# A change to a kernel

A Trainium2 kernel in raw Bass. Each change is traced through the code before it is run; then its result is given, and at the end why.

## The inputs

From the reference program:

~~~python
kernel_name = 'mk_xattn_seq_d4_seqx_r8_403a2b'
~~~

The reference program's inputs, by name, type and shape:

~~~text
x: float32 [4, 256, 256]
ctx_1024: float32 [4, 256, 128]
pos_1xS: int32 [1, 256]
mask_BxS2_bk0: bool [4, 256]
mask_BxS_ik0: int32 [4, 256]
L0_xattn_ln_q_g: float32 [256]
L0_xattn_ln_q_b: float32 [256]
L0_xattn_Wq: float32 [256, 1024]
L0_xattn_Wkv: float32 [128, 2048]
L0_xattn_Wo: float32 [1024, 256]
L0_xattn_attn_gate: float32 [1]
L0_xattn_ln_ff_g: float32 [256]
L0_xattn_ln_ff_b: float32 [256]
L0_xattn_W1: float32 [256, 1024]
L0_xattn_W2: float32 [1024, 256]
L0_xattn_ff_gate: float32 [1]
L1_xattn_ln_in_w: float32 [256]
L1_xattn_ln_post_attn_w: float32 [256]
L1_xattn_ln_post_cross_w: float32 [256]
L1_xattn_v_qkv: float32 [256, 768]
L1_xattn_l_qkv: float32 [256, 768]
L1_xattn_v_dense: float32 [256, 256]
L1_xattn_l_dense: float32 [256, 256]
L1_xattn_cq_w: float32 [256, 128]
L1_xattn_ckv_w: float32 [128, 256]
L1_xattn_cdense_w: float32 [128, 256]
L1_xattn_v_gate: float32 [256, 688]
L1_xattn_v_up: float32 [256, 688]
L1_xattn_v_down: float32 [688, 256]
L1_xattn_l_gate: float32 [256, 688]
L1_xattn_l_up: float32 [256, 688]
L1_xattn_l_down: float32 [688, 256]
L2_xattn_W_mem: float32 [256, 128]
L2_xattn_W_gate: float32 [256, 512]
L2_xattn_b_gate: float32 [256]
L2_xattn_norm_w: float32 [256]
L3_xattn_ln_q_g: float32 [256]
L3_xattn_ln_q_b: float32 [256]
L3_xattn_Wq: float32 [256, 1024]
L3_xattn_Wkv: float32 [128, 2048]
L3_xattn_Wo: float32 [1024, 256]
L3_xattn_attn_gate: float32 [1]
L3_xattn_ln_ff_g: float32 [256]
L3_xattn_ln_ff_b: float32 [256]
L3_xattn_W1: float32 [256, 1024]
L3_xattn_W2: float32 [1024, 256]
L3_xattn_ff_gate: float32 [1]
~~~

## The kernel

This version passes the check below. Parts that the changes do not touch are left out, as marked.

~~~python
from contextlib import ExitStack
import numpy as np
import concourse.bass as bass
from concourse import mybir
# ... lines 5 to 10 stand in the diff
AX_X = mybir.AxisListType.X
P = 128
B, T, D = 4, 256, 256
TT, KD = T // P, D // P
DC = 128
SLOTS = 2
ITERS = B // SLOTS
H = 16
# ... lines 19 to 21 left out
SD = D // H
CD = DC // H
MLP = 688
MT = -(-MLP // P)
MLAST = MLP - (MT - 1) * P
NEG = 1.0e30
# ... lines 28 to 34 stand in the diff
PHASES = {0: "x", 1: "self", 2: "cross", 3: "mem", 4: "x"}
def schedule():
    matrix, vector = [], []
    def step(kind, phase, s, i=0):
        if kind not in NO_BANK:
            matrix.append((kind, phase, s, i))
        if kind in ("out", "ff2"):
            matrix.append((kind + "_rest", phase, s, i))
        vector.append((kind, phase, s, i))
    def run(kind, phase, s, n, first=0):
        for i in range(first, n):
            step(kind, phase, s, i)
    def each(kind, phase, n=1):
# ... lines 48 to 53 stand in the diff
            if i == len(items):
                for f in filler:
# ... lines 56 to 60 left out
            if 0 <= i - LAG_D < len(items):
                step("divide", *items[i - LAG_D])
            if 0 <= i - LAG_T < len(items):
                step("probsT", *items[i - LAG_T])
            o = i - LAG_O
# ... lines 66 to 71 stand in the diff
    def onward(last, last_phase, phase, filler=()):
        step(last, last_phase, 0)
# ... lines 74 to 86 left out
    def feed_forward(phase, filler=()):
# ... lines 88 to 111 left out
    tiles = [(s, t) for s in range(SLOTS) for t in range(TT)]
# ... lines 113 to 159 left out
def head_of(phase, i):
    kind = PHASES[phase]
    if kind == "self":
        return 8 * (i // 8) + 2 * (i % 4) + i % 8 // 4
    if kind == "cross":
        return 4 * (i % 4) + i // 4
    return i
def values_bank(phase, s, b):
    per = {"x": 1, "self": 2, "cross": 4, "mem": 1}[PHASES[phase]]
# ... lines 169 to 171 left out
):
    matrix_order, vector_order = schedule()
    unit, fills = {}, {}
    turns, uses, filled_before = {r: 0 for r in RINGS}, [0] * BANKS, [0] * BANKS
    for kind, phase, s, i in matrix_order:
        if kind in NO_BANK:
# ... lines 178 to 183 stand in the diff
                continue
        first, banks = RINGS[ring]
        b = first + turns[ring] % banks
        turns[ring] += 1
        unit[key] = (b, uses[b])
# ... lines 189 to 193 left out
    for order in (matrix_order, vector_order):
        seen = {}
        for step in order:
            seen[step[0]] = seen.get(step[0], 0) + 1
            assert nth.setdefault(step, seen[step[0]]) == seen[step[0]]
# ... lines 199 to 205 stand in the diff
                assert top[0] <= nc.sbuf_usable_end, (name, top[0])
            tensor = nc.alloc_sbuf_tensor_at(name, list(shape), dtype, offset=offset)
            return tensor.ap() if hasattr(tensor, "ap") else tensor
        def region(size):
            at = top[0]
            top[0] += size
            assert top[0] <= nc.sbuf_usable_end, top[0]
            return at
        KB = 1024
# ... lines 215 to 226 left out
        w_cdense = place("w_cdense", [P, D])
        w_gate = place("w_gate", [P, 2 * KD, D])
# ... lines 229 to 234 stand in the diff
        half = place("half", [P, TT])
        gates = place("gates", [P, 4])
        gates_raw = place("gates_raw", [P, 4])
        fusion_rows = place("fusion_rows", [P, 2, D])
        expert = place("expert", [P, SLOTS, 2, T])
        media = place("media", [P, SLOTS, T])
        media_raw = place("media_raw", [P, SLOTS, T], U8)
        x, h, hT, ctxT, kmem, vmem = [], [], [], [], [], []
        qT, kT, v, g_act, qs, ks, qc, kc, vs, vc, sg, acts, slot_at = ([] for _ in range(13))
        for s in range(SLOTS):
# ... lines 245 to 259 left out
            kc.append(place(f"kc{s}", [P, 4, T]))
            vs.append(place(f"vs{s}", [P, TT, H, 32], at=big + 16 * KB))
            vc.append(place(f"vc{s}", [P, TT, H, 32], at=big + 20 * KB))
# ... lines 263 to 269 stand in the diff
        probsT = place("probsT", [P, PTS, 2 * T], at=probsT_at)
        negmax = place("negmax", [P, SMALL, TT])
        sums = place("sums", [P, SMALL, TT])
        rsum = place("rsum", [P, SMALL, TT])
        stats = place("stats", [P, SLOTS, TT, 6])
# ... lines 275 to 283 stand in the diff
        pos_f = place("pos_f", [P, T], at=probsT_at + KB)
        pos_n = place("pos_n", [P, T], at=probsT_at + 2 * KB)
        onehot = place("onehot", [P, TT, T], at=probsT_at + 3 * KB)
# ... lines 287 to 289 left out
        mctx = [place(f"mctx{s}", [P, TT, D], at=qT_at[s]) for s in range(SLOTS)]
        mz = [place(f"mz{s}", [P, TT, D], at=qT_at[s] + 2 * KB) for s in range(SLOTS)]
        mg = [place(f"mg{s}", [P, TT, D], at=qT_at[s] + 4 * KB) for s in range(SLOTS)]
        bank = [ctx.enter_context(nc.psum_tensor(f"bank{i}", [P, 512], F32)) for i in range(8)]
        def sem(name):
            return ctx.enter_context(nc.semaphore(name))
        filled = [sem(f"bank{i}_filled") for i in range(8)]
        drained = [sem(f"bank{i}_drained") for i in range(8)]
        negmax_ready = sem("negmax_ready")
        exp_ready = sem("exp_ready")
        probs_ready = sem("probs_ready")
        sums_inverted = sem("sums_inverted")
        values_done = sem("values_done")
        h_ready = sem("h_ready")
        var_ready = sem("var_ready")
        rstd_ready = sem("rstd_ready")
        stack_ready = sem("stack_ready")
        split_ready = sem("split_ready")
        silu_ready = sem("silu_ready")
        acts_ready = sem("acts_ready")
# ... lines 310 to 315 stand in the diff
        mlp_loaded = sem("mlp_loaded")
        ff3_loaded = sem("ff3_loaded")
# ... lines 318 to 324 stand in the diff
        ident_loaded = sem("ident_loaded")
        ctx_loaded = sem("ctx_loaded")
# ... lines 327 to 336 left out
        late_loaded = sem("late_loaded")
        setup_pe = sem("setup_pe")
        setup_dve = sem("setup_dve")
# ... lines 340 to 346 stand in the diff
        def wait_filled(eng, key):
            eng.wait_ge(filled[unit[key][0]], fills[key])
        def wait_drained(eng, key):
            b, n = unit[key]
            eng.wait_ge(drained[b], n + 1)
        def wait_free(pe, key):
# ... lines 353 to 359 stand in the diff
            return nth[("scores", phase, s, hd)] - 1
# ... lines 361 to 373 stand in the diff
        split_no = {step: n + 1 for n, step in enumerate(st for st in vector_order if st[0] == "ksplit")}
        root_no = {step: n + 1 for n, step in enumerate(st for st in vector_order if st[0] in ("stats", "fuse"))}
        block = ctx.enter_context(nc.Block())
        @block.sync
        def _(sp):
            def load_attention(layer, done):
                sp.dma_start(w_kv[:, 0:INNER], xw[layer]["Wkv"][:, 0:INNER]).then_inc(done[0], 16)
                sp.dma_start(w_kv[:, INNER:], xw[layer]["Wkv"][:, INNER:]).then_inc(done[1], 16)
                sp.dma_start(w_q[:, :, :], xw[layer]["Wq"].rearrange("(k p) n -> p k n", p=P)).then_inc(done[2], 16)
                sp.dma_start(w_o[:, :, :], xw[layer]["Wo"].rearrange("(k p) n -> p k n", p=P)).then_inc(done[3], 16)
            def load_ff(layer, done):
                sp.dma_start(w_1[:, :, :], xw[layer]["W1"].rearrange("(k p) n -> p k n", p=P)).then_inc(done, 16)
# ... lines 386 to 438 left out
        def _(pe):
# ... lines 440 to 446 left out
            last.then_inc(setup_pe, 1)
            pe.wait_ge(ident_loaded, 16)
# ... lines 449 to 459 stand in the diff
                    if hd % 4 == 0:
                        wait_drained(pe, ("qproj", phase, s, hd // 4))
                        wait_drained(pe, ("kproj", phase, s, hd // 4))
                elif hd == 0:
                    for u in range(2 * TT):
                        wait_drained(pe, ("stackT", phase, s, u))
# ... lines 466 to 472 stand in the diff
                        elif kind == "self":
                            n = (t + 1) * P
                            q, k, j, r, rows = qs[s], ks[s], (hd + a) // 4, 32 * ((hd + a) % 4), SD
                        else:
                            q, k, j, r, rows = qc[s], kc[s], (hd + a) // 4, 32 * ((hd + a) % 4), CD
                        last = mm(bank_of(key)[:, t * T:t * T + n], q[r:r + rows, j, tok(t)], k[r:r + rows, j, 0:n],
                                  start=True, stop=True, tile_position=(r, 0))
                        if t == TT - 1:
                            last.then_inc(filled[unit[key][0]], 1)
            def scores(phase, s, hd):
                if PHASES[phase] != "mem":
# ... lines 484 to 491 stand in the diff
                for t in range(TT):
                    for k in range(KD):
# ... lines 494 to 516 stand in the diff
                key, opens, closes = values_bank(phase, s, b)
                if opens:
                    wait_free(pe, key)
                O = bank_of(key)
                heads = [0] if kind == "mem" else [4 * b + a for a in range(4)]
                if b == 0:
                    if kind == "x":
                        for u in range(4):
                            wait_drained(pe, ("vproj", phase, s, u))
# ... lines 526 to 528 left out
                    elif kind == "cross":
                        wait_drained(pe, ("ckv", 2, s, 0))
# ... lines 531 to 537 stand in the diff
                        for k in range(TT):
                            last = mm(O[:, t * D:(t + 1) * D], pt[:, k, t * P:(t + 1) * P], vmem[s][:, k, :],
# ... lines 540 to 564 stand in the diff
                for cols, terms in pieces:
                    rows = terms[0][0].shape[-1]
                    for n, (stationary, moving) in enumerate(terms):
                        last = mm(bank_of(key)[0:rows, cols], stationary, moving,
                                  start=(n == 0), stop=(n == len(terms) - 1))
                last.then_inc(filled[unit[key][0]], 1)
            def most_and_rest(step, terms):
# ... lines 572 to 582 left out
                if rest:
                    last.then_inc(filled[unit[key][0]], 1)
            def turn(key, tiles):
                wait_free(pe, key)
                for n, tile in enumerate(tiles):
                    last = tr(bank_of(key)[:, n * P:(n + 1) * P], tile, ident[:, :])
                last.then_inc(filled[unit[key][0]], 1)
            with pe.Fori(0, ITERS) as it:
                for step in matrix_order:
                    kind, phase, s, i = step
                    if kind == "scores":
                        if step == ("scores", 1, 0, 0):
                            pe.wait_ge(late_loaded, 16 * LATE_DMAS)
# ... lines 596 to 601 stand in the diff
                        if s == 0:
                            pe.wait_ge(ctx_loaded, it * (16 * SLOTS) + 16 * SLOTS)
                        turn(step, [ctx_in_sb[s][:, t, 0:DC] for t in range(TT)])
                    elif kind == "hT":
                        if phase == 3:
                            wait_drained(pe, ("down", 5, s, 0))
                            src = x[s]
# ... lines 609 to 654 left out
                    elif kind == "qk":
                        if i == 0:
                            wait_drained(pe, ("hT", 1, s, 0))
                            if s == 0:
                                pe.wait_ge(l1_loaded, 16 * L1_DMAS)
# ... lines 660 to 664 left out
                    elif kind == "stackT":
                        if phase == 1:
# ... lines 667 to 674 stand in the diff
                                wait_drained(pe, ("cq", 2, s, 0))
                            elif t == 0:
                                pe.wait_ge(split_ready, split_no[("ksplit", 2, s, 0)])
                            tmp = qc_tmp[s] if which else kc_tmp[:, s]
                            tiles = [tmp[:, t, j, :, :] for j in range(4)]
                        turn(step, tiles)
                    elif kind in ("out", "out_rest") and phase == 1:
                        if kind == "out":
                            for g in range(2):
                                wait_drained(pe, ("O", 1, s, g))
# ... lines 685 to 725 left out
        def _(act):
            def copy(dst, src, scale=1.0):
                return nc.scalar.activation(dst, src, ACT.Copy, scale=scale)
# ... lines 729 to 738 left out
            with act.Fori(0, ITERS) as it:
                for step in vector_order:
# ... lines 741 to 778 left out
                    elif kind == "stackT":
# ... lines 780 to 783 left out
                        else:
                            t = i % TT
                            dst = (kc if i < TT else qc)[s][:, :, t * P:(t + 1) * P]
                        copy(dst, block4).then_inc(free, 1)
                    elif kind == "mem":
                        copy((kmem, vmem)[i][s][:, :, :], src[:, :].rearrange("p (k t) -> p k t", k=2),
                             (float(D) ** -0.5, 1.0)[i]).then_inc(free, 1)
                    elif kind == "gateup":
# ... lines 792 to 820 stand in the diff
                act.drain().then_inc(engines_done, 1)
                act.wait_ge(iteration_open, it + 1)
        @block.gpsimd
        def _(pool):
            def by_k(w):
# ... lines 826 to 831 stand in the diff
            for e, w in enumerate(("v_qkv", "l_qkv")):
                pool.dma_start(w_qkv[:, e, :, :], by_k(l1[w])).then_inc(l1_loaded, 16)
            for e, w in enumerate(("v_dense", "l_dense")):
# ... lines 835 to 839 left out
            with pool.Fori(0, ITERS) as it:
                for step in vector_order:
                    kind, phase, s, i = step
                    if kind in ("stats", "fuse"):
                        pool.wait_ge(var_ready, root_no[step])
                        nc.gpsimd.tensor_tensor(rstd[:, s, :], ms[:, s, :], half[:, :], ALU.pow).then_inc(rstd_ready, 1)
                    elif kind == "values" and phase == 0 and i == 3:
# ... lines 847 to 852 stand in the diff
        def _(dve):
            steps = [0]
            def then(ins):
                steps[0] += 1
                ins.then_inc(dve_step, 1)
                dve.wait_ge(dve_step, steps[0])
# ... lines 859 to 890 left out
            with dve.Fori(0, ITERS) as it:
# ... lines 892 to 898 left out
                for step in vector_order:
# ... lines 900 to 925 left out
                    elif kind == "hT" and phase in (1, 5):
                        wait_filled(dve, step)
                        for k in range(KD):
                            c, cols = GAIN[phase] + k, slice(k * T, (k + 1) * T)
                            for e in range(2):
                                last = stt(out=hT[s][:, e, k, :], in0=src[:, cols], scalar=gains[:, c:c + 1],
# ... lines 932 to 970 stand in the diff
                        if not closes:
                            continue
                        dve.wait_ge(values_done, nth[step])
                        O = bank_of(key)
# ... lines 975 to 990 stand in the diff
                        wait_filled(dve, step)
# ... lines 992 to 994 left out
                        if kind == "ff2" or what == "x":
                            g = {0: 0, 6: 1, 4: 2, 10: 3}[phase]
                            stt(out=x[s][:, :, :], in0=delta, scalar=gates[:, g:g + 1], in1=x[s][:, :, :],
                                op0=ALU.mult, op1=ALU.add).then_inc(free, 1)
                        else:
                            tt(x[s][:, :, :], delta, x[s][:, :, :], ALU.add).then_inc(free, 1)
                    elif kind == "rotary":
# ... lines 1002 to 1006 left out
                        if n >= 2:
                            wait_filled(dve, ("stackT", 1, (n - 2) // TT, 2 * ((n - 2) % TT) + 1))
                        if n:
                            dve.wait_ge(stack_ready, n)
# ... lines 1011 to 1013 left out
                        tt(rot_b[:, :, :, 0:half_d], src[:, :, :, half_d:SD],
                           sin[:, :, :, 0:half_d].to_broadcast([P, 2, H, half_d]), ALU.mult)
                        ins = tt(rot_b[:, :, :, half_d:SD], src[:, :, :, 0:half_d],
# ... lines 1017 to 1033 stand in the diff
                        for c in range(4):
                            for t in range(TT):
                                heads = vc[s][:, t, :, :].rearrange("p (a c) d -> p a c d", c=4)
                                vals = both[:, t, 1, :, :].rearrange("p (a c) d -> p a c d", c=4)
                                last = copy(heads[:, :, c, CD * c:CD * c + CD], vals[:, :, c, :])
                        last.then_inc(drained[unit[ckv][0]], 1)
# ... lines 1040 to 1074 left out
_GAINS = [f"L{n}_xattn_{g}" for n in (0, 3) for g in ("ln_q_g", "ln_q_b", "ln_ff_g", "ln_ff_b")]
# ... lines 1076 to 1079 left out
    causal = np.zeros((P, 2 * P), f)
# ... lines 1081 to 1084 left out
    rows = np.concatenate([cos, cos, -sin, sin], -1)
    rot = np.concatenate([rows * f(-float(SD) ** -0.5), rows], -1).astype(f)
    ones = np.zeros((6, 32), f)
# ... lines 1088 to 1091 left out
    ones = np.tile(ones.reshape(1, -1), (P, 1))
# ... lines 1093 to 1102 left out
        return nc.dram_tensor(name, a.shape, mybir.dt.from_np(a.dtype), kind="ExternalInput").ap()
# ... lines 1104 to 1106 left out
    media = feed("media_mask", inputs["mask_BxS2_bk0"])
    expert = feed("expert_mask", inputs["mask_BxS_ik0"])
# ... lines 1109 to 1111 left out
    columns = [np.asarray(inputs[k]).reshape(KD, P).T for k in _GAINS]
# ... lines 1113 to 1115 left out
    consts = {k: feed(f"const_{k}", a) for k, a in _constants().items()}
# ... lines 1117 to 1120 left out
~~~

## The check

Each version is built for the chip and then run in the instruction-level simulator with its race detector on. The run must end, and the outputs must be finite and agree with the reference within bounds. A version can fail by a data race, a semaphore race, a deadlock, NaN or inf, wrong values, a read of memory that it has not written, or a refusal by the build. The simulator fills memory that was never written with NaN and refuses most reads of bytes that still belong to an earlier tile.

## Change 1, to the kernel above

~~~diff
--- before.py
+++ after.py
@@ -5,6 +5,7 @@
 F32 = mybir.dt.float32
 F32R = mybir.dt.float32r
 I32 = mybir.dt.int32
+BF16 = mybir.dt.bfloat16
 U8 = mybir.dt.uint8
 ALU = mybir.AluOpType
 ACT = mybir.ActivationFunctionType
@@ -28,7 +29,7 @@
 BIG = 3.0e38
 LN_EPS, RMS_EPS = 1e-5, 1e-6
 BANKS = 8
-RINGS = {"scores": (0, 5), "probsT": (5, 2), "values": (7, 1), "others": (5, 3)}
+RINGS = {"scores": (0, 5), "probsT": (5, 2), "values": (7, 1), "others": (5, 3), "flips": (0, 7)}
 TOGETHER = {"x": 2, "self": 4, "cross": 4}
 PROBS, PTS, SMALL, MASKED = 6, 8, 8, 2
 LAG_D, LAG_T, LAG_O = 2, 5, 7
@@ -48,6 +49,9 @@
         for s in range(SLOTS):
             run(kind, phase, s, n)
     def attention(phase, heads, filler=()):
+        if PHASES[phase] in ("self", "cross"):
+            flipped_attention(phase)
+            return
         items = [(phase, s, h) for s in range(SLOTS) for h in range(heads)]
         batch = min(4, heads)
         for i in range(len(items) + LAG_O):
@@ -66,6 +70,19 @@
             if 0 <= o < len(items) and o % batch == batch - 1:
                 phase, s, h = items[o]
                 step("values", phase, s, h // batch)
+    def flipped_attention(phase):
+        groups = [(s, j) for s in range(SLOTS) for j in range(4)]
+        for g in range(len(groups) + 2):
+            if 0 <= g - 1 < len(groups):
+                step("again", phase, *groups[g - 1])
+            if g < len(groups):
+                s, j = groups[g]
+                run("scores", phase, s, 4 * j + 4, 4 * j)
+            if g >= 2:
+                step("values", phase, *groups[g - 2])
+            if 0 <= g - 1 < len(groups):
+                s, j = groups[g - 1]
+                run("flipped", phase, s, 4 * j + 4, 4 * j)
     def norm(phase, s):
         step("stats", phase, s)
         step("norm", phase, s)
@@ -178,6 +195,8 @@
             continue
         key = (kind, phase, s, i)
         ring = kind if kind in RINGS else "others"
+        if kind in ("scores", "again", "flipped") and PHASES[phase] in ("self", "cross"):
+            ring = "flips"
         if kind == "values":
             key, opens, _ = values_bank(phase, s, i)
             if not opens:
@@ -199,7 +218,7 @@
     with ExitStack() as ctx:
         top = [-(-nc.sbuf_base // 64) * 64]
         def place(name, shape, dtype=F32, at=None):
-            size = int(np.prod(shape[1:])) * (1 if dtype == U8 else 4)
+            size = int(np.prod(shape[1:])) * {U8: 1, BF16: 2}.get(dtype, 4)
             offset = top[0] if at is None else at
             if at is None:
                 top[0] += -(-size // 64) * 64
@@ -229,6 +248,9 @@
         w_memT = place("w_memT", [P, D])
         ident = place("ident", [P, P])
         causal = place("causal", [P, 2 * P])
+        causal_half = place("causal_half", [P, P], BF16)
+        ident_half = place("ident_half", [P, 2, P], BF16)
+        ones = place("ones", [P, 6, 32])
         iota = place("iota", [P, TT])
         gains = place("gains", [P, 22])
         rot = place("rot", [P, TT, 2, 2, SD])
@@ -263,7 +285,8 @@
             sg.append(place(f"sg{s}", [P, MT, T], at=big))
             acts.append(place(f"acts{s}", [P, 2, MT, T], at=big + 6 * KB))
         ctx_in_sb = [h[s] for s in range(SLOTS)]
-        masked = place("masked", [P, MASKED, TT, T])
+        masked_at = region(MASKED * TT * T * 4)
+        masked = place("masked", [P, MASKED, TT, T], at=masked_at)
         probs_at = region(PROBS * TT * T * 4)
         probs = place("probs", [P, PROBS, TT, T], at=probs_at)
         probsT_at = region(PTS * 2 * T * 4)
@@ -275,9 +298,10 @@
         mv = place("mv", [P, SLOTS, TT, 2])
         ms = place("ms", [P, SLOTS, TT])
         rstd = place("rstd", [P, SLOTS, TT])
-        qk_tmp = place("qk_tmp", [P, 2, 2, H, 32], at=probsT_at)
-        rot_a = place("rot_a", [P, 2, H, SD], at=probs_at)
-        rot_b = place("rot_b", [P, 2, H, SD], at=probs_at + 2 * KB)
+        q_tok = place("q_tok", [P, SLOTS, TT, H, 32], at=probs_at)
+        k_tok = place("k_tok", [P, 2, H, 32], at=probs_at + 8 * KB)
+        rot_a = place("rot_a", [P, 2, H, SD], at=masked_at)
+        rot_b = place("rot_b", [P, 2, H, SD], at=masked_at + 2 * KB)
         kc_tmp = place("kc_tmp", [P, SLOTS, TT, 4, 4, 32], at=probsT_at + 8 * KB)
         qc_tmp = [place(f"qc_tmp{s}", [P, TT, 4, 4, 32], at=slot_at[s] + 8 * KB) for s in range(SLOTS)]
         pos_raw = place("pos_raw", [P, T], I32, at=probsT_at)
@@ -310,6 +334,7 @@
         mgate_ready = sem("mgate_ready")
         vs_zeroed = sem("vs_zeroed")
         vc_zeroed = sem("vc_zeroed")
+        halves_ready = sem("halves_ready")
         dve_step = sem("dve_step")
         ff0_loaded = sem("ff0_loaded")
         attn3_loaded = sem("attn3_loaded")
@@ -318,7 +343,7 @@
         engines_done = sem("engines_done")
         per_iteration = [s.num for s in (
             *filled, *drained, negmax_ready, exp_ready, probs_ready, sums_inverted, values_done, h_ready, var_ready,
-            rstd_ready, stack_ready, split_ready, silu_ready, acts_ready, mgate_ready, vs_zeroed, vc_zeroed, dve_step,
+            rstd_ready, stack_ready, split_ready, silu_ready, acts_ready, mgate_ready, vs_zeroed, vc_zeroed, halves_ready, dve_step,
             ff0_loaded, attn3_loaded, mlp_loaded, ff3_loaded, engines_done)]
         assert per_iteration == list(range(per_iteration[0], per_iteration[0] + len(per_iteration)))
         iteration_open = sem("iteration_open")
@@ -340,7 +365,7 @@
         setup_act = sem("setup_act")
         setup_pool = sem("setup_pool")
         setup_step = sem("setup_step")
-        ATTN_DMAS, FF_DMAS, MLP_DMAS, L1_DMAS, LATE_DMAS = 4, 2, 4 + 2 * 2, 6, 4
+        ATTN_DMAS, FF_DMAS, MLP_DMAS, L1_DMAS, LATE_DMAS = 4, 2, 4 + 2 * 2, 6, 5
         GAIN = {0: 0, 6: 4, 4: 8, 10: 12, 1: 16, 5: 18, 2: 20}
         def bank_of(key):
             return bank[unit[key][0]]
@@ -353,7 +378,7 @@
             b, n = unit[key]
             if n:
                 pe.wait_ge(drained[b], n)
-        unit_kinds_act = {"ctxT", "kproj", "vproj", "qproj", "ff1", "v", "stackT", "mem", "gateup", "mctxT"}
+        unit_kinds_act = {"ctxT", "kproj", "vproj", "qproj", "ff1", "v", "stackT", "mem", "gateup", "mctxT", "again", "flipped"}
         def heads_of(phase):
             return 1 if PHASES[phase] == "mem" else H
         def head_no(phase, s, hd):
@@ -361,13 +386,15 @@
         def by_no():
             return {head_no(p_, s_, i_): (p_, s_, i_) for k_, p_, s_, i_ in vector_order if k_ == "scores"}
         head_at = by_no()
-        what_at = [PHASES[head_at[n][0]] for n in range(len(head_at))]
-        divided = [what_at[n] in ("x", "self", "cross") for n in range(len(head_at))]
-        summed = [divided[n] or what_at[n] == "mem" for n in range(len(head_at))]
-        def divided_no(n):
-            return sum(divided[:n + 1])
-        def inverted_no(n):
-            return sum(summed[:n + 1])
+        by_rows = [head_at[n] for n in range(len(head_at)) if PHASES[head_at[n][0]] in ("x", "mem")]
+        row_no = {at: m for m, at in enumerate(by_rows)}
+        def divided_no(m):
+            return sum(PHASES[at[0]] == "x" for at in by_rows[:m + 1])
+        def wait_inverted(eng, m):
+            if PHASES[by_rows[m][0]] == "x":
+                eng.wait_ge(sums_inverted, divided_no(m))
+            else:
+                wait_drained(eng, ("scores", *by_rows[m]))
         def readers_no(n):
             phase, s, i = head_at[n]
             return nth[("values", phase, s, i // min(4, heads_of(phase)))]
@@ -449,11 +476,6 @@
             pe.wait_ge(setup_dve, 2)
             tok = lambda t: slice(t * P, (t + 1) * P)
             wide = lambda t: slice(t * T, (t + 1) * T)
-            def wait_scores_bank(n):
-                before = n - RINGS["scores"][1]
-                if before >= 0:
-                    taken = negmax_ready if PHASES[head_at[before][0]] in ("x", "self") else exp_ready
-                    pe.wait_ge(taken, before + 1)
             def scores_together(phase, s, hd):
                 kind = PHASES[phase]
                 if kind == "x":
@@ -466,7 +488,7 @@
                 for t in range(TT):
                     for a in range(TOGETHER[kind]):
                         if t == 0:
-                            wait_scores_bank(head_no(phase, s, hd + a))
+                            wait_free(pe, ("scores", phase, s, hd + a))
                         key, n = ("scores", phase, s, hd + a), T
                         if kind == "x":
                             q, k, j, r, rows = qT[s], kT[s], hd // 2, XD * a, XD
@@ -484,8 +506,8 @@
                     if hd % TOGETHER[PHASES[phase]] == 0:
                         scores_together(phase, s, hd)
                     return
-                key, n = ("scores", phase, s, hd), head_no(phase, s, hd)
-                wait_scores_bank(n)
+                key = ("scores", phase, s, hd)
+                wait_free(pe, key)
                 S = bank_of(key)[:, :].rearrange("p (t k) -> p t k", t=TT)
                 wait_drained(pe, ("hT", 3, s, 0))
                 wait_drained(pe, ("mem", 3, s, 0))
@@ -494,23 +516,48 @@
                         last = mm(S[:, t, :], hT[s][:, 0, k, t * P:(t + 1) * P], kmem[s][:, k, :],
                                   start=(k == 0), stop=(k == KD - 1))
                 last.then_inc(filled[unit[key][0]], 1)
+            def again(phase, s, j):
+                for hd in range(4 * j, 4 * j + 4):
+                    wait_drained(pe, ("scores", phase, s, hd))
+                turn(("again", phase, s, j),
+                     [q_tok[:, s, t, 4 * j:4 * j + 4, :] if phase == 1 else qc_tmp[s][:, t, j, :, :] for t in range(TT)])
+            def flipped(phase, s, hd):
+                if hd % 4:
+                    return
+                j = hd // 4
+                wait_drained(pe, ("again", phase, s, j))
+                q, k, rows = (qs[s], ks[s], SD + 1) if phase == 1 else (qc[s], kc[s], CD + 1)
+                for t in range(TT):
+                    for a in range(4):
+                        key, r = ("flipped", phase, s, hd + a), 32 * a
+                        if t == 0:
+                            wait_free(pe, key)
+                        q0 = t * P if phase == 1 else 0
+                        last = mm(bank_of(key)[:, t * T:t * T + T - q0], k[r:r + rows, j, tok(t)], q[r:r + rows, j, q0:T],
+                                  start=(phase == 2 or t == 0), stop=(phase == 2), tile_position=(r, 0))
+                        if t == TT - 1 and phase == 2:
+                            last.then_inc(filled[unit[key][0]], 1)
+                if phase == 1:
+                    if s == 0 and hd == 0:
+                        pe.wait_ge(halves_ready, 1)
+                    for a in range(4):
+                        key = ("flipped", phase, s, hd + a)
+                        corners = bank_of(key)[:, :].rearrange("p (t c q) -> p t c q", t=TT, c=2)[:, :, 0, :]
+                        mm(corners, causal_half[:, :], ident_half[:, :, :],
+                           start=False, stop=True).then_inc(filled[unit[key][0]], 1)
             def probs_transposed(phase, s, hd):
-                key, n = ("probsT", phase, s, hd), head_no(phase, s, hd)
+                key = ("probsT", phase, s, hd)
+                m = row_no[(phase, s, hd)]
                 wait_free(pe, key)
-                if divided[n]:
-                    pe.wait_ge(probs_ready, divided_no(n))
+                if PHASES[phase] == "x":
+                    pe.wait_ge(probs_ready, divided_no(m))
                 else:
-                    pe.wait_ge(exp_ready, n + 1)
+                    pe.wait_ge(exp_ready, m + 1)
                 PT = bank_of(key)
                 for t in range(TT):
                     for k in range(TT):
-                        if PHASES[phase] == "self":
-                            if k > t:
-                                continue
-                            at = t * P if k == 0 else 2 * P
-                        else:
-                            at = k * T + t * P
-                        last = tr(PT[:, at:at + P], probs[:, n % PROBS, t, k * P:(k + 1) * P], ident[:, :])
+                        at = k * T + t * P
+                        last = tr(PT[:, at:at + P], probs[:, m % PROBS, t, k * P:(k + 1) * P], ident[:, :])
                 last.then_inc(filled[unit[key][0]], 1)
             def values(phase, s, b):
                 kind = PHASES[phase]
@@ -531,7 +578,7 @@
                     else:
                         wait_drained(pe, ("mem", 3, s, 1))
                 for hd in heads:
-                    wait_drained(pe, ("probsT", phase, s, hd))
+                    wait_drained(pe, ("probsT" if kind in ("x", "mem") else "flipped", phase, s, hd))
                 if kind == "mem":
                     pt = probsT[:, head_no(phase, s, 0) % PTS, :].rearrange("p (k q) -> p k q", k=TT)
                     for t in range(TT):
@@ -540,25 +587,27 @@
                                       start=(k == 0), stop=(k == TT - 1))
                     last.then_inc(values_done, 1)
                     return
-                for pair in ([0, 1], [2, 3]) if kind == "x" else ([0, 1, 2, 3],):
-                    for k in range(TT):
-                        for a in pair:
-                            hd = heads[a]
-                            pt = probsT[:, head_no(phase, s, hd) % PTS, :]
-                            if kind == "x":
+                if kind == "x":
+                    for pair in ([0, 1], [2, 3]):
+                        for k in range(TT):
+                            for a in pair:
+                                hd = heads[a]
+                                pt = probsT[:, head_no(phase, s, hd) % PTS, :]
                                 last = mm(O[XD * (a % 2):XD * (a % 2) + XD, T * (a // 2):T * (a // 2) + T],
                                           v[s][:, k, hd * XD:(hd + 1) * XD], pt[:, k * T:(k + 1) * T],
                                           start=(k == 0), stop=(k == TT - 1))
-                            elif kind == "self":
-                                first, final = b % 2 == 0 and k == 0, b % 2 == 1 and k == TT - 1
-                                q0 = k * P
-                                last = mm(O[32 * a:32 * a + 32, q0:T], vs[s][:, k, head_of(phase, hd), :],
-                                          pt[:, k * T:k * T + T - q0], start=first, stop=final,
+                else:
+                    per, c0, vals = (2, 0, vs[s]) if kind == "self" else (4, 2, vc[s])
+                    first, final = b % per == 0, b % per == per - 1
+                    for at in (0, T):
+                        for k in range(TT):
+                            q0 = k * P if kind == "self" else 0
+                            for a in range(4):
+                                pt = probsT[:, head_no(phase, s, heads[a]) % PTS, :]
+                                columns = ones[:, c0 + b % per, :] if at else vals[:, k, head_of(phase, heads[a]), :]
+                                last = mm(O[32 * a:32 * a + 32, at + q0:at + T], columns, pt[:, k * T:k * T + T - q0],
+                                          start=first and k == 0 and at == 0, stop=final and k == TT - 1 and at == T,
                                           tile_position=(0, 32 * a))
-                            else:
-                                first, final = b == 0 and k == 0, b == 3 and k == TT - 1
-                                last = mm(O[32 * a:32 * a + 32, 0:T], vc[s][:, k, head_of(phase, hd), :],
-                                          pt[:, k * T:(k + 1) * T], start=first, stop=final, tile_position=(0, 32 * a))
                 last.then_inc(values_done, 1)
             def products(key, pieces):
                 wait_free(pe, key)
@@ -596,6 +645,10 @@
                         scores(phase, s, i)
                     elif kind == "probsT":
                         probs_transposed(phase, s, i)
+                    elif kind == "again":
+                        again(phase, s, i)
+                    elif kind == "flipped":
+                        flipped(phase, s, i)
                     elif kind == "values":
                         values(phase, s, i)
                     elif kind == "ctxT":
@@ -667,8 +720,8 @@
                             t, which = i // 2, i % 2
                             if which == 0:
                                 pe.wait_ge(stack_ready, nth[("rotary", 1, s, t)])
-                            buf = (s * TT + t) % 2
-                            tiles = [qk_tmp[:, buf, which, 4 * j:4 * j + 4, :] for j in range(4)]
+                            src = k_tok[:, (s * TT + t) % 2] if which else q_tok[:, s, t]
+                            tiles = [src[:, 4 * j:4 * j + 4, :] for j in range(4)]
                         else:
                             t, which = i % TT, i // TT
                             if t == 0 and which:
@@ -792,29 +845,38 @@
                         rows = slice(0, P if i < MT - 1 else MLAST)
                         nc.scalar.activation(sg[s][rows, i, :], src[rows, 0:T], ACT.Silu).then_inc(silu_ready, 1)
                     elif kind == "probs":
-                        what, n = PHASES[phase], head_no(phase, s, i)
+                        what, m = PHASES[phase], row_no[(phase, s, i)]
                         key = ("scores", phase, s, i)
-                        act.wait_ge(negmax_ready, n + 1)
-                        if n >= PROBS:
-                            wait_filled(act, ("probsT", *head_at[n - PROBS]))
-                        if n >= SMALL and summed[n] and summed[n - SMALL]:
-                            act.wait_ge(sums_inverted, inverted_no(n - SMALL))
+                        if what == "x":
+                            wait_drained(act, key)
+                        else:
+                            act.wait_ge(negmax_ready, s + 1)
+                        if m >= PROBS:
+                            wait_filled(act, ("probsT", *by_rows[m - PROBS]))
+                        if m >= SMALL:
+                            wait_inverted(act, m - SMALL)
                         for t in range(TT):
-                            cols = (t + 1) * P if what == "self" else T
-                            if what in ("x", "self"):
-                                scores, sign = masked[:, n % MASKED, t, 0:cols], -1.0
+                            if what == "x":
+                                scores, sign = masked[:, m % MASKED, t, :], -1.0
                             else:
-                                scores, sign = bank_of(key)[:, t * T:t * T + cols], 1.0
-                            total = {"accum_out": sums[:, n % SMALL, t:t + 1]} if summed[n] else {}
-                            last = nc.scalar.activation(probs[:, n % PROBS, t, 0:cols], scores, ACT.Exp,
-                                                        bias=negmax[:, n % SMALL, t:t + 1], scale=sign, **total)
+                                scores, sign = bank_of(key)[:, t * T:(t + 1) * T], 1.0
+                            last = nc.scalar.activation(probs[:, m % PROBS, t, :], scores, ACT.Exp,
+                                                        bias=negmax[:, m % SMALL, t:t + 1], scale=sign,
+                                                        accum_out=sums[:, m % SMALL, t:t + 1])
                         last.then_inc(exp_ready, 1)
                     elif kind == "probsT":
-                        n, cols = head_no(phase, s, i), 3 * P if PHASES[phase] == "self" else 2 * T
+                        n = head_no(phase, s, i)
                         if n >= PTS:
                             act.wait_ge(values_done, readers_no(n - PTS))
                         wait_filled(act, step)
-                        copy(probsT[:, n % PTS, 0:cols], bank_of(step)[:, 0:cols]).then_inc(drained[unit[step][0]], 1)
+                        copy(probsT[:, n % PTS, :], bank_of(step)[:, :]).then_inc(drained[unit[step][0]], 1)
+                    elif kind == "again":
+                        copy((qs if phase == 1 else qc)[s][:, i, :], src[:, 0:T]).then_inc(free, 1)
+                    elif kind == "flipped":
+                        n, cols, sign = head_no(phase, s, i), 3 * P if phase == 1 else 2 * T, -1.0 if phase == 1 else 1.0
+                        if n >= PTS:
+                            act.wait_ge(values_done, readers_no(n - PTS))
+                        nc.scalar.activation(probsT[:, n % PTS, 0:cols], src[:, 0:cols], ACT.Exp, scale=sign).then_inc(free, 1)
                     elif kind == "mgate":
                         wait_drained(act, step)
                         nc.scalar.activation(mg[s][:, :, :], mz[s][:, :, :], ACT.Sigmoid).then_inc(mgate_ready, 1)
@@ -826,6 +888,7 @@
                 return w.rearrange("(k p) n -> p k n", p=P)
             pool.wait_ge(wq_loaded, 16)
             pool.dma_start(causal[:, :], consts["causal"]).then_inc(late_loaded, 16)
+            pool.dma_start(ones[:, :, :], consts["ones"].rearrange("p (n c) -> p n c", c=32)).then_inc(late_loaded, 16)
             pool.dma_start(w_memT[:, :], l2["W_mem"]).then_inc(late_loaded, 16)
             pool.dma_start(w_gate[:, :, :], by_k(l2["W_gate"])).then_inc(late_loaded, 16)
             pool.dma_start(fusion_rows[:, :, :], fusion_rows_in.partition_broadcast(P)).then_inc(late_loaded, 16)
@@ -847,6 +910,12 @@
                         pool.wait_ge(values_done, nth[step])
                         nc.gpsimd.memset(vc[s][:, :, :, :], 0.0).then_inc(vc_zeroed, 1)
                         nc.gpsimd.memset(vs[s][:, :, :, :], 0.0).then_inc(vs_zeroed, 1)
+                        if s == 0:
+                            pool.wait_ge(late_loaded, 16 * LATE_DMAS)
+                            nc.gpsimd.tensor_copy(causal_half[:, :], causal[:, P:2 * P])
+                            for n in range(2):
+                                last = nc.gpsimd.tensor_copy(ident_half[:, n, :], ident[:, :])
+                            last.then_inc(halves_ready, 1)
                 pool.drain().then_inc(engines_done, 1)
                 pool.wait_ge(iteration_open, it + 1)
         @block.vector
@@ -932,39 +1001,44 @@
                                            in1=expert[:, s, e, :], op0=ALU.mult, op1=ALU.mult)
                         last.then_inc(free, 1)
                     elif kind == "scores":
-                        n = head_no(phase, s, i)
                         wait_filled(dve, step)
-                        if n >= SMALL:
-                            dve.wait_ge(exp_ready, n - SMALL + 1)
+                        if what in ("x", "mem"):
+                            m = row_no[(phase, s, i)]
+                            if m >= SMALL:
+                                dve.wait_ge(exp_ready, m - SMALL + 1)
                         if what in ("x", "self"):
-                            if n >= MASKED:
-                                dve.wait_ge(exp_ready, n - MASKED + 1)
+                            if what == "x" and m >= MASKED:
+                                dve.wait_ge(exp_ready, m - MASKED + 1)
+                            if what == "self" and s * H + i >= MASKED:
+                                wait_drained(dve, ("scores", phase, *divmod(s * H + i - MASKED, H)))
+                            buf = m % MASKED if what == "x" else i % MASKED
                             for t in range(TT):
                                 if what == "x":
-                                    cols, mask = T, media[:, s, :]
+                                    cols, mask, to = T, media[:, s, :], negmax[:, m % SMALL, t:t + 1]
                                 else:
                                     cols, mask = (t + 1) * P, causal[:, (TT - 1 - t) * P:TT * P]
+                                    to = q_tok[:, s, t, i, SD:SD + 1]
                                 last = nc.vector.tensor_tensor_reduce(
-                                    out=masked[:, n % MASKED, t, 0:cols], in0=bank_of(step)[:, t * T:t * T + cols],
-                                    in1=mask, scale=1.0, scalar=BIG, op0=ALU.add, op1=ALU.min,
-                                    accum_out=negmax[:, n % SMALL, t:t + 1])
-                            last.then_inc(negmax_ready, 1)
+                                    out=masked[:, buf, t, 0:cols], in0=bank_of(step)[:, t * T:t * T + cols],
+                                    in1=mask, scale=1.0, scalar=BIG, op0=ALU.add, op1=ALU.min, accum_out=to)
+                            last.then_inc(drained[unit[step][0]], 1)
                         else:
-                            nc.vector.tensor_reduce(negmax[:, n % SMALL, :],
-                                                    bank_of(step)[:, :].rearrange("p (t k) -> p t k", t=TT),
-                                                    AX_X, ALU.max, negate=True).then_inc(negmax_ready, 1)
-                    elif kind == "divide" and summed[head_no(phase, s, i)]:
-                        n = head_no(phase, s, i)
-                        dve.wait_ge(exp_ready, n + 1)
-                        recip = nc.vector.reciprocal(rsum[:, n % SMALL, :], sums[:, n % SMALL, :])
+                            to, done = ((negmax[:, m % SMALL, :], negmax_ready) if what == "mem" else
+                                        (qc_tmp[s][:, :, i // 4, i % 4, CD], drained[unit[step][0]]))
+                            nc.vector.tensor_reduce(to, bank_of(step)[:, :].rearrange("p (t k) -> p t k", t=TT),
+                                                    AX_X, ALU.max, negate=True).then_inc(done, 1)
+                    elif kind == "divide":
+                        m = row_no[(phase, s, i)]
+                        dve.wait_ge(exp_ready, m + 1)
+                        recip = nc.vector.reciprocal(rsum[:, m % SMALL, :], sums[:, m % SMALL, :])
+                        if what == "mem":
+                            recip.then_inc(drained[unit[("scores", phase, s, i)][0]], 1)
+                            continue
                         recip.then_inc(sums_inverted, 1)
-                        if not divided[n]:
-                            continue
-                        dve.wait_ge(sums_inverted, inverted_no(n))
+                        dve.wait_ge(sums_inverted, divided_no(m))
                         for t in range(TT):
-                            cols = (t + 1) * P if what == "self" else T
-                            p_t = probs[:, n % PROBS, t, 0:cols]
-                            last = ts(p_t, p_t, rsum[:, n % SMALL, t:t + 1], None, ALU.mult)
+                            p_t = probs[:, m % PROBS, t, :]
+                            last = ts(p_t, p_t, rsum[:, m % SMALL, t:t + 1], None, ALU.mult)
                         last.then_inc(probs_ready, 1)
                     elif kind == "values":
                         key, _, closes = values_bank(phase, s, i)
@@ -975,16 +1049,21 @@
                         if what == "x":
                             last = copy(qT[s][:, 2 * i:2 * i + 2, :], O[:, :].rearrange("p (k t) -> p k t", k=2))
                         elif what in ("self", "cross"):
+                            rsums, divided = h[s][:, 0, :], h[s][:, 1, :]
+                            if what == "self" and i // 2:
+                                wait_drained(dve, ("O", phase, s, i // 2 - 1))
+                            then(nc.vector.reciprocal(rsums, O[:, T:2 * T]))
                             if what == "self":
+                                then(tt(divided, O[:, 0:T], rsums, ALU.mult))
                                 for e in range(2):
-                                    last = tt(hT[s][:, e, i // 2, :], O[:, 0:T], expert[:, s, e, :], ALU.mult)
+                                    last = tt(hT[s][:, e, i // 2, :], divided, expert[:, s, e, :], ALU.mult)
                             else:
-                                last = copy(hT[s][:, 1, 0, :], O[:, 0:T])
+                                last = tt(hT[s][:, 1, 0, :], O[:, 0:T], rsums, ALU.mult)
                         else:
-                            n = head_no(phase, s, 0)
-                            dve.wait_ge(sums_inverted, inverted_no(n))
+                            m = row_no[(phase, s, 0)]
+                            wait_drained(dve, ("scores", phase, s, 0))
                             for t in range(TT):
-                                last = ts(mctx[s][:, t, :], O[:, t * D:(t + 1) * D], rsum[:, n % SMALL, t:t + 1],
+                                last = ts(mctx[s][:, t, :], O[:, t * D:(t + 1) * D], rsum[:, m % SMALL, t:t + 1],
                                           None, ALU.mult)
                         last.then_inc(drained[unit[key][0]], 1)
                     elif kind in ("out", "ff2", "down"):
@@ -1017,17 +1096,20 @@
                                  sin[:, :, :, half_d:SD].to_broadcast([P, 2, H, half_d]), ALU.mult)
                         ins.then_inc(drained[unit[qk][0]], 1)
                         wait_drained(dve, qk)
-                        for c in range(2):
-                            a, b = (r[:, :, :, :].rearrange("p w (g a c) d -> p (w g) a c d", a=4, c=2)[:, :, :, c, :]
-                                    for r in (rot_a, rot_b))
-                            dst = qk_tmp[:, buf, :, :, :].rearrange("p w (g c a) d -> p (w g) c a d", a=4, c=2)[:, :, c, :, 0:SD]
-                            last = tt(dst, a, b, ALU.add)
+                        if n < 2:
+                            nc.vector.memset(k_tok[:, buf, :, SD:SD + 1], -1.0)
+                        for dst, w in ((q_tok[:, s, i], 0), (k_tok[:, buf], 1)):
+                            for c in range(2):
+                                a, b = (r[:, w, :, :].rearrange("p (g a c) d -> p g a c d", a=4, c=2)[:, :, :, c, :]
+                                        for r in (rot_a, rot_b))
+                                last = tt(dst.rearrange("p (g c a) d -> p g c a d", a=4, c=2)[:, :, c, :, 0:SD], a, b, ALU.add)
                         last.then_inc(stack_ready, 1)
                     elif kind == "ksplit":
                         ckv = ("ckv", 2, s, 0)
                         wait_filled(dve, ckv)
                         both = bank_of(ckv)[:, :].rearrange("p (t w h d) -> p t w h d", t=TT, w=2, h=H)
                         for t in range(TT):
+                            nc.vector.memset(kc_tmp[:, s, t, :, :, CD:CD + 1], 1.0)
                             last = copy(kc_tmp[:, s, t, :, :, 0:CD], both[:, t, 0, :, :].rearrange("p (a n) d -> p n a d", n=4))
                         last.then_inc(split_ready, 1)
                         dve.wait_ge(vc_zeroed, s + 1)
~~~

### Trace

1. The hunks, in order.
- `BF16` is added. `RINGS` gains `"flips": (0, 7)`, banks 0 to 6.
- `attention` hands self and cross to `flipped_attention`, with steps `again`, `scores`, `values`, `flipped`.
- `place` sizes BF16. New buffers are `causal_half`, `ident_half`, `ones`. `masked_at` is named.
- `q_tok` and `k_tok` sit on `probs`, `rot_a` and `rot_b` on `masked`.
- `halves_ready` joins the semaphores, and `LATE_DMAS` becomes 5.
- Row numbering `row_no` covers x and mem only. `wait_inverted` is new, and score banks use `drained`.
- PE gets `again`, `flipped` and new values with ones columns.
- ACT gets the exp of flipped scores. Pool makes the half copies.
- DVE writes the row maximum beside q, inverts sums from PSUM, and sets constant columns in k.

2. Sizes. `q_tok` is 2·2·16·32·4 = 8192 bytes and `k_tok` 2·16·32·4 = 4096. Together they make 12288, exactly `PROBS * TT * T * 4`. `rot_a` and `rot_b` are 2048 each, against 4096 in `masked`. New space is 256 + 512 + 768 bytes. The whole SBUF total is in omitted lines, so it cannot be formed.

3. Is unwritten padding transposed? `q_tok` columns 17 to 31, which DVE never writes, go through PE, and column 16 goes through PE before DVE writes it. They lie on `probs`, whose six slots are all written over 256 columns per tile in phase 0 (32 x heads). The padding is finite. `kc_tmp` padding lies on probsT slots 4 to 7, whose x copies are 512 wide. Padding rows never enter the products, since `rows` is `SD + 1` = 17 or `CD + 1` = 9.

4. Do signs agree? In self, q carries -SD^-0.5, so the bank holds -S. The `min` reduction gives -max into `q_tok[..., SD:SD+1]`. With k column -1.0 the product is -S + max, and `scale=-1.0` gives exp(S - max). In cross, `negate=True` stores -max, the k column is 1.0, and sign 1.0 gives exp(S - max). Both hold.

5. Causal corners. Self k-tile 0 fills columns 0:256 and k-tile 1 columns 256:384. The view `[:, :, 0, :]` names 0:128 and 256:384. The product `causal_half.T @ ident` gives out[k, q] = causal[q, k], the needed orientation. BF16 holds 1e30 as a finite number, and ACT reads exactly 0:384.

6. Written bits. For self, `start=(phase == 2 or t == 0)` clears the bank at t=0. Tile t=1 with start False finds clear bits and overwrites, then the mask adds. The Trainium skill's PSUM page says `first_mm` clears the whole bank for the written quadrants, which supports this. Each row tile a has its own bank. The mask product comes later and uses all rows, overlapping that bank's earlier row tile. In cross both t start, and nothing accumulates across them.

7. Values. Bank 7 takes data in 0:256 and sums in 256:512. Start is true only for `first and k == 0 and at == 0`, once in each 32-partition quadrant a. The sums' first write finds clear bits. Self k=1 covers q 128:256 in both halves. For odd b, start stays False and adds. The rows of `ones` are filled in omitted lines. Its shape (6, 32) matches c0 of 0 with two rows and c0 of 2 with four. `consts["ones"]` also rests on an unprinted return.

8. Bank ring, by hand. A cycle takes A, S×4, F×4, nine turns over seven banks. The last F reuses the bank of the cycle's first S, which was filled before F's loop and which DVE drains with only a fill wait and its own earlier drain. S3 reuses the previous cycle's first F, whose ACT exp needs values of head n-8. For group g-2 those are values of group g-4, already issued. `again(g-1)` needs only scores of group g-1 drained. No circle of waits forms.

9. Can two increments meet one wait on `drained[b]`? DVE drains scores, ACT drains again and flipped. PE refills bank b only after `wait_free` sees the previous count, so increments of one bank are serial. Mem scores drain at `divide`, after `exp_ready`, so ACT has finished with the bank. `fills` advances once per key, and both new kinds increment `filled` once.

10. Row counters. `exp_ready` now rises only for x and mem, and m is 0 to 31, then 32 and 33, then phase 4. For m=32 ACT waits on `negmax_ready` s + 1 = 1, raised only by mem. `wait_inverted` at m=40 tests row 32 through its bank's drain, at m=39 row 31 through `divided_no` = 32. The two agree with the producers.

11. Write hazards. DVE writes `q_tok` column 16 after the scores fill, which follows `stackT` on PE. `again` waits on four drained scores and rereads `q_tok`. ACT rewrites `qs[:, j]` after the `again` fill, behind PE's score reads. In self, `masked` is reused after `wait_drained` on the scores two back. `rot_a` reuse keeps `dve.wait_ge(stack_ready, n)`. `k_tok` is reused after the odd `stackT` fill, and its -1 column is set for n = 0, 1, enough for two buffers.

12. Is `h` free for `rsums` and `divided`? Phase 1 `hT` was transposed before qk. `then` orders the reciprocal and the multiply. For i//2 = 1, `wait_drained(dve, ("O", phase, s, 0))` covers reuse. For cross, `qc_tmp` must survive attention at `slot_at + 8 KB`; neighbours there are set in omitted lines, though kc is allocated separately.

13. Halves and DMAs. Five `late_loaded` increments are issued by Pool before its loop, so its wait of 80 can be met. `halves_ready` sits between `vc_zeroed` and `dve_step` both in creation and list, so the consecutive assertion holds. Pool reads and writes SBUF only. PE waits for 1 before the first mask product. In the next trip the rewrite is behind the iteration barrier.

14. Operand rules. Row tiles start at 32a with 17 or 9 rows. The mask product has both operands BF16 and 256 moving columns. Whether `mm` recasts its operands stands in omitted lines 440 to 446, and whether a filler was ever handed to self or cross stands in omitted lines 113 to 159. ACT exp reads PSUM and writes fp32 SBUF. DVE `tt` of `O` and `rsums` takes one PSUM input.

15. Weighing. No printed line yields a fault. The riskiest new access is the mask product adding into banks part-filled by row tiles, closed by `start=False` after the `t == 0` clear, with `filled` raised only on it. Left over are `mm` with BF16, a dropped filler and the life of `qc_tmp`. The forecast is a pass.

Verdict before the run: it passes the check (chance of passing: 77 in 100).

### Result

The version passed the check. It also gave the right result on a Trainium2 chip.

## Why change 1 passed

A near version failed with a data race:

~~~text
RaceCondition: Single-core race (core 0)
WRITE(masked_114) without proper synchronization with prior op WRITE(masked_114) which is DVE instruction #355, but this WRITE is only synchronized with DVE instructions through #354.
[cut]
~~~

From that version to this one:

~~~diff
--- before.py
+++ after.py
@@ -535,5 +535,5 @@
                         q0 = t * P if phase == 1 else 0
                         last = mm(bank_of(key)[:, t * T:t * T + T - q0], k[r:r + rows, j, tok(t)], q[r:r + rows, j, q0:T],
-                                  start=True, stop=(phase == 2), tile_position=(r, 0))
+                                  start=(phase == 2 or t == 0), stop=(phase == 2), tile_position=(r, 0))
                         if t == TT - 1 and phase == 2:
                             last.then_inc(filled[unit[key][0]], 1)
@@ -1010,4 +1010,6 @@
                             if what == "x" and m >= MASKED:
                                 dve.wait_ge(exp_ready, m - MASKED + 1)
+                            if what == "self" and s * H + i >= MASKED:
+                                wait_drained(dve, ("scores", phase, *divmod(s * H + i - MASKED, H)))
                             buf = m % MASKED if what == "x" else i % MASKED
                             for t in range(TT):
~~~

The easiest place to break is the scratch `masked` in the self phase. Its two buffers, `buf = ... i % MASKED`, are written by `tensor_tensor_reduce` in turn, one for the even heads and one for the odd heads, and nothing reads them there, because `flipped` recomputes the exponentials from a fresh product. So no reader's semaphore orders a rewrite behind the write two heads earlier. This version adds `wait_drained(dve, ("scores", phase, *divmod(s * H + i - MASKED, H)))`, which waits for the drain that the second `t` write of that earlier head raises. H is 16, so the parity of `i` carries across slots.

The near version lacks that wait. Its message names two writes of `masked_114` and DVE instruction #355, synchronized only through #354. The added wait is the only differing line that orders DVE writes of `masked`, and it orders self heads two apart, which share a buffer. The rule, that a same-engine rewrite on DVE needs a wait or an explicit drain, is drawn from the message.

The near version also had `start=True` for both k-tiles. By the PSUM page, the second clears the bank's bits, so on the chip the mask product would overwrite the first corner instead of adding: wrong values there, not run, since the race came first. `start=(phase == 2 or t == 0)` leaves those bits set.

The trace in hindsight. The forecast was right. Step 11 decided it: it found the `masked` reuse closed by the drain two heads back, though only in one line, while step 15 ranked the mask product first. Step 6 closed the second near fault, the `start` flag.

Step 8 is false in "S3 reuses the previous cycle's first F". With nine turns over seven banks, S2 meets that first F and S3 meets the second; the waits still form no circle, since both F exponentials need only values of group g-4.

Steps 7, 12 and 14 rested on left-out lines: the fill of `ones`, the life of `qc_tmp`, the operands of `mm` and a possible filler. The pass shows that none of these broke this run.

To carry over. When a change takes away the readers of a rotating scratch buffer, check that the writer waits for its own earlier write to the same slot. When a later product is to add into a bank, check that no `start` in between clears its bits.
